# A change to a kernel

A Trainium2 kernel in raw Bass. Each change is traced through the code before it is run; then its result is given, and at the end why.

## The inputs

From the reference program:

~~~python
kernel_name = 'mk_xattn_ffn_d1_seqx_r8_4426e5'
~~~

The reference program's inputs, by name, type and shape:

~~~text
x: float32 [64, 128, 128]
ctx_1024: float32 [64, 120, 128]
mask_BxS2_bf0: bool [64, 120]
L0_xattn_Wq: float32 [128, 128]
L0_xattn_bq: float32 [128]
L0_xattn_Wk: float32 [128, 128]
L0_xattn_bk: float32 [128]
L0_xattn_Wv: float32 [128, 128]
L0_xattn_bv: float32 [128]
L0_xattn_Wo: float32 [128, 128]
L0_xattn_bo: float32 [128]
L0_ffn_Wr: float32 [8, 128]
L0_ffn_W1: float32 [8, 128, 512]
L0_ffn_b1: float32 [8, 512]
L0_ffn_W2: float32 [8, 512, 128]
L0_ffn_b2: float32 [8, 128]
~~~

## The kernel

This version passes the check below. Parts that the changes do not touch are left out, as marked.

~~~python
from contextlib import ExitStack
import concourse.bass as bass
from concourse import mybir
F32 = mybir.dt.float32
F32R = mybir.dt.float32r
U32 = mybir.dt.uint32
I32 = mybir.dt.int32
BF16 = mybir.dt.bfloat16
ALU = mybir.AluOpType
ACT = mybir.ActivationFunctionType
AX = mybir.AxisListType
P = 128
MASKED = -float(2**100)
EPS = 1e-5
class At:
# ... lines 16 to 19 left out
        return At(self.quad + n // 4 if n // 4 else self.quad, n % 4)
    def count(self, each, more=0):
# ... lines 22 to 35 stand in the diff
    NTOK = B * S
    TN = TB // P
    NT = (2 * NTOK + E * (TB - 1)) // TB
    REGION = NTOK + TB
    SPARE = E * REGION
# ... lines 41 to 45 left out
    SCALE = float(DH) ** -0.5
    N2 = 2 * S
    K2 = 2 * KL
    NK = N2 + K2
    NP = 6
    ND = 4
    NC = 3
    with ExitStack() as st:
        sb = lambda name, shape, dt=F32: st.enter_context(nc.sbuf_tensor(name, shape, dt))
        sem = lambda name: st.enter_context(nc.semaphore(name))
        two = lambda name: [sem(f"{name}{k}") for k in range(2)]
        four = lambda name: [sem(f"{name}{k}") for k in range(4)]
        xres = sb("xres", [P, B, D])
        x2s = sb("x2s", [P, N2])
        xn = [sb(f"xn{k}", [P, 2, D]) for k in range(2)]
        rows = [sb(f"rows{k}", [P, 2, 2, ROW]) for k in range(4)]
# ... lines 62 to 73 stand in the diff
        ots = [sb(f"ots{k}", [P, G, S]) for k in range(2)]
        rden = sb("rden", [P, G, J])
        on = sb("on", [P, H, DH])
# ... lines 77 to 88 stand in the diff
        wrT = sb("wrT", [P, E])
        stats = sb("stats", [P, 4, 6])
# ... lines 91 to 107 left out
        before = sb("before", [P, E], BF16)
# ... lines 109 to 139 left out
        lead_ofs = sb("lead_ofs", [1, HEAD])
        rest = sb("rest", [1, E])
# ... lines 142 to 162 stand in the diff
        scores = bank[2:4]
        heads = bank[4]
        narrow = bank[5]
        small = bank[6:8]
# ... lines 167 to 175 stand in the diff
            sem(k) for k in ("st_done", "ag_done", "ln_chain", "nt_done", "lnx_done", "ln2_done", "dve_chain"))
# ... lines 177 to 183 stand in the diff
        ot_taken, ott_full, rc_done, on_done = sem("ot_taken"), sem("ott_full"), sem("rc_done"), sem("on_done")
        ont_full, ont_taken, wo_full, x1_done = sem("ont_full"), sem("ont_taken"), sem("wo_full"), sem("x1_done")
        x2t_full, x2t_taken, rl_full, rl_taken = sem("x2t_full"), sem("x2t_taken"), sem("rl_full"), sem("rl_taken")
        top_max, top_sub, top_exp, pick_chain, share_chain, routed = (
            sem(k) for k in ("top_max", "top_sub", "top_exp", "pick_chain", "share_chain", "routed"))
        pos_full, pos_taken, pos_chain, pos_done, kept = (
            sem(k) for k in ("pos_full", "pos_taken", "pos_chain", "pos_done", "kept"))
        scat, rows2 = four("scat"), sem("rows2")
        zrow_done, spare_done, b_in = sem("zrow_done"), sem("spare_done"), sem("b_in")
        wraw_in, wsplit, wsave = two("wraw_in"), sem("wsplit"), two("wsave")
        cnt_full, tables, tails, tail_done, early_full, led = (
            sem(k) for k in ("cnt_full", "tables", "tails", "tail_done", "early_full", "led"))
        x_tile, w1_tile, w2_tile, b_tile, y_out = four("x_tile"), four("w1_tile"), four("w2_tile"), four("b_tile"), four("y_out")
        xt_full, xt_hi, xt_lo, id_done = (sem(k) for k in ("xt_full", "xt_hi", "xt_lo", "id_done"))
        h_full, h_hi, h_val, h_lo = sem("h_full"), sem("h_hi"), sem("h_val"), sem("h_lo")
        yt_full, yt_taken, yr_full, yr_taken = sem("yt_full"), sem("yt_taken"), sem("yr_full"), sem("yr_taken")
        y_in, fin_a, fin_b = [sem(f"y_in{k}") for k in range(4)], sem("fin_a"), sem("fin_b")
        xd = nc.dram_tensor("xd", (SPARE + TB, ROW), F32, kind="Internal").ap()
        yd = nc.dram_tensor("yd", (2 * NTOK, D), F32, kind="Internal").ap()
# ... lines 203 to 208 stand in the diff
        WUNITS = {2 * u: u for u in range(2 * E)}
        def chunk(c):
            return 0 <= c < NCH
# ... lines 212 to 230 left out
        def _(sp):
            def load_x(i):
                a, b = XGROUPS[i]
# ... lines 234 to 290 stand in the diff
            sp.dma_start(bvT[:, :], bv).then_inc(w_in2, 16)
            sp.dma_start(bob[:, :], bo.rearrange("(a n) -> a n", a=1).to_broadcast([P, D])).then_inc(w_in2, 16)
# ... lines 293 to 300 stand in the diff
                if n == -2:
                    sp.dma_start(wrT[:, :], Wr).then_inc(w_in, 16)
                    sp.dma_start(bsb[:, :, :], b12).then_inc(b_in, 16)
                if n == 0:
                    sp.wait_ge(zrow_done, 2)
                    sp.dma_start(xd[SPARE:SPARE + TB, :].rearrange("(p n) w -> p n w", p=P), zrows[:, :, :]).then_inc(spare_done, 16)
                if n >= -1 and n % 4 == 3 and n + 9 < NCH:
# ... lines 308 to 312 left out
                if n + 1 in WUNITS:
# ... lines 314 to 316 left out
                    sp.dma_start(hid[:, u % 2, :], (W1, W2)[u % 2][u // 2]).then_inc(wraw_in[u % 2], 16)
                if chunk(n + 3):
                    spread_high(n + 3)
                if chunk(n + 1):
                    maxima(n + 1)
                if chunk(n + 3):
                    spread_low(n + 3)
                if n - 1 in WUNITS:
                    u = WUNITS[n - 1]
# ... lines 326 to 334 stand in the diff
                sp.wait_ge(wsave[w], 16 * E)
            sp.wait_ge(b_in, 16)
            def expert(t):
                return sp.value_load(tab_e[0:1, bass.ds(t.count(1), 1)], min_val=0, max_val=E - 1)
            def load_w1(f, e):
                sp.dma_start(wtile[f.phase][:, :, 0, :].bitcast(F32),
# ... lines 341 to 345 left out
            def step(t, n):
# ... lines 347 to 350 left out
                def load_rows(f):
                    row = sp.value_load(tab_r[0:1, bass.ds(f.count(1), 1)], min_val=0, max_val=SPARE)
                    sp.dma_start(xrow[f.phase][:, :, :],
                                 xd[bass.ds(row, TB), :].rearrange("(p n) w -> p n w", p=P)).then_inc(x_tile[f.phase], 16)
# ... lines 355 to 357 left out
                if n == -1:
# ... lines 359 to 361 left out
                    routed_to(NCH - 4)
                    load_rows(start[0])
                    second(start[0])
                    first(start[1])
# ... lines 366 to 372 stand in the diff
                    load_rows(start[2])
                    sp.wait_ge(tails, 1)
                    for e in range(E):
                        row = sp.value_load(tab_t[0:1, e:e + 1], min_val=0, max_val=SPARE - TB)
                        sp.dma_start(xd[bass.ds(row, TB), :].rearrange("(p n) w -> p n w", p=P), zrows[:, :, :]).then_inc(tail_done, 16)
# ... lines 378 to 384 left out
                for d in (4,):
                    if has(n, d):
                        f = t + d
                        e = expert(f)
                        row = sp.value_load(tab_r[0:1, bass.ds(f.count(1), 1)], min_val=0, max_val=SPARE)
# ... lines 390 to 412 left out
            def load_y(k, q):
                sp.dma_start(yin[k], yd.rearrange("(t r) d -> t r d", t=P)[:, bass.ds(q * 2 * TN, 2 * TN), :]).then_inc(y_in[k], 16)
            for k in range(NY):
                load_y(k, k)
            with sp.Fori(0, NQ // NY - 1) as it:
                for k in range(NY):
                    sp.wait_ge(fin_b, it * NY + (k + 1))
                    load_y(k, it * NY + (k + NY))
        @block.gpsimd
        def _(pool):
            g = nc.gpsimd
            g.memset(ident[:, :], 0.0).then_inc(ident_done, 1)
            pool.wait_ge(ident_done, 1)
            g.affine_select(out=ident[:, :], in_=ident[:, :], compare_op=ALU.not_equal, fill=1.0, base=0,
# ... lines 427 to 434 stand in the diff
                pool.wait_ge(vs_zero, 2)
# ... lines 436 to 448 left out
                g.iota(idf[:, :], [[2, 2], [1, 2]], base=0, channel_multiplier=2 * B, allow_small_or_imprecise_dtypes=True).then_inc(kept, 1)
                g.iota(thr[:], [[0, E], [TB, NTOK // TB]], base=0, channel_multiplier=0, allow_small_or_imprecise_dtypes=True).then_inc(kept, 1)
                g.iota(tix[:], [[1, NT], [0, E]], base=-HEAD, channel_multiplier=0, allow_small_or_imprecise_dtypes=True).then_inc(kept, 1)
                g.iota(lead_ofs[:], [[TB, HEAD]], base=0, channel_multiplier=0, allow_small_or_imprecise_dtypes=True).then_inc(kept, 1)
                g.iota(jump[:, :, E], [[TB, NT]], base=-HEAD * TB, channel_multiplier=0, allow_small_or_imprecise_dtypes=True).then_inc(kept, 1)
# ... lines 454 to 467 left out
            def root(n):
                i = n + 4
                pool.wait_ge(ag_done, i + 1)
                g.tensor_scalar(ve[:, :], mv[:, :, 1], 1.0, EPS, ALU.mult, ALU.add).then_inc(ln_chain, 1)
# ... lines 472 to 474 left out
                g.tensor_tensor(yy[0][:, :], ve[:, :], ys[0][:, :], ALU.mult).then_inc(ln_chain, 1)
                pool.wait_ge(ln_chain, 6 * i + 3)
                g.tensor_tensor(yy[1][:, :], yy[0][:, :], ys[0][:, :], ALU.mult).then_inc(ln_chain, 1)
                pool.wait_ge(ln_chain, 6 * i + 4)
                g.tensor_scalar(yy[2][:, :], yy[1][:, :], 0.5, -1.5, ALU.mult, ALU.add).then_inc(ln_chain, 1)
                pool.wait_ge(ln_chain, 6 * i + 5)
                g.tensor_tensor(neg[:, :], yy[2][:, :], ys[0][:, :], ALU.mult).then_inc(ln_chain, 1)
# ... lines 482 to 485 left out
                    pool.wait_ge(ln2_done, n - 2)
# ... lines 487 to 493 stand in the diff
                rw = rows[r % 4]
                g.tensor_scalar(rw[:, :, 1, 0:D], rw[:, :, 0, 0:D], 1.0, 0.0, ALU.mult, ALU.add).then_inc(rows2, 1)
                g.tensor_scalar(rw[:, :, :, D:D + 1].bitcast(I32).rearrange("p b k a -> p (b k a)"), idf[:, :], 1.0, 0.0, ALU.mult, ALU.add).then_inc(rows2, 1)
                pool.wait_ge(rows2, 3 * r + 2)
                g.tensor_scalar(idf[:, :], idf[:, :], 1.0, 4.0, ALU.mult, ALU.add).then_inc(rows2, 1)
                pool.wait_ge(rows2, 3 * r + 3)
            def split_weights(u):
                e, w = divmod(u, 2)
# ... lines 502 to 504 left out
                g.tensor_scalar(wsp[:, 0, w, :], hid[:, w, :], 1.0, 0.0, ALU.mult, ALU.add).then_inc(wsplit, 1)
                pool.wait_ge(wsplit, 2 * u + 1)
                g.tensor_tensor(wsp[:, 1, w, :], hid[:, w, :], wsp[:, 0, w, :], ALU.subtract).then_inc(wsplit, 1)
# ... lines 508 to 555 left out
        def _(dve):
# ... lines 557 to 562 left out
            def put(ins):
                chain[0] += 1
                ins.then_inc(dve_chain, 1)
            def settle():
                dve.wait_ge(dve_chain, chain[0])
            def normalise(w):
# ... lines 569 to 573 left out
                v.tensor_tensor(on[:], src[:, :, 0:DH],
                                rden[:].rearrange("p g (j a) -> p (g j) a", a=1).to_broadcast([P, H, DH]),
                                ALU.mult).then_inc(on_done, 1)
            def residual(w):
                dve.wait_ge(wo_full, w + 1)
                dve.wait_ge(xbo_done, w // 2 + 1)
                xb = xres[:, w:w + 1, :].rearrange("p a d -> p (a d)")
# ... lines 581 to 599 stand in the diff
                nsrc = small[1][0:J * G * 2, 0:S]
                v.tensor_scalar(negm[c % 2][:, 0, :], nsrc, -1.0, None, ALU.mult).then_inc(nm_split, 1)
                dve.wait_ge(nm_split, 2 * c + 1)
                v.scalar_tensor_tensor(negm[c % 2][:, 1, :], nsrc, -1.0, negm[c % 2][:, 0, :], ALU.mult, ALU.subtract).then_inc(nm_split, 1)
# ... lines 604 to 714 left out
            def slot(n):
# ... lines 716 to 749 left out
                    choose(n - 3)
# ... lines 751 to 768 stand in the diff
                put(v.memset(ones[:, :], 1.0))
                put(v.memset(before[:, :], 0.0))
            def output_bias():
                dve.wait_ge(w_in2, 32)
                dve.wait_ge(bo_done, 1)
                v.tensor_tensor(bob[:, :], heads[:, 0:D], bob[:, :], ALU.add).then_inc(bo_done, 1)
            def lower_x(t):
                dve.wait_ge(xt_hi, t.count(1, 1))
                v.tensor_tensor(xTl[t.parity], bank[4][:, :], xTh[t.parity], ALU.subtract).then_inc(xt_lo, 1)
            for n in SLOTS:
# ... lines 779 to 786 stand in the diff
                    settle()
            dve.wait_ge(cnt_full, 1)
            counts = small[0][0:1, 0:E]
            v.tensor_tensor(tab_t[:, :], counts, region[0:1, :], ALU.add).then_inc(tails, 1)
            link(v.tensor_tensor(over[:], counts.rearrange("a (e j) -> a e j", j=1).to_broadcast([1, E, NTOK // TB]), thr[:], ALU.is_gt))
            link(v.tensor_reduce(fill[:, :], over[:], op=ALU.add, axis=AX.X))
            link(v.scalar_tensor_tensor(rest[:, :], lead_at[:, 0:E], -float(HEAD), fill[:, :], ALU.mult, ALU.add))
            link(v.tensor_tensor_scan(cum[:, :], rest[:, :], rest[:, :], 0.0, ALU.add, ALU.max))
# ... lines 795 to 802 left out
            v.tensor_scalar(tab_r[:, HEAD:NT], tile_r[:, HEAD:NT], lead_row[:, 0:1], float(SPARE), ALU.add, ALU.min).then_inc(tables, 1)
            lower_x(At(0, 0))
            def lower(t, c):
                dve.wait_ge(h_val, t.count(HC, c + 1))
                v.tensor_tensor(hhl[:, 1, c, :], hid[:, c % 2, :], hhl[:, 0, c, :], ALU.subtract).then_inc(h_lo, 1)
            def step(t, n):
                for c in range(HC):
# ... lines 810 to 813 left out
                    if c == 2 and has(n, -1):
# ... lines 815 to 819 left out
                        v.tensor_tensor(yrow[p.parity][:], bank[6][:, :].rearrange("p (n d) -> p n d", n=TN),
                                        sht[p.phase][:].rearrange("p (n a) -> p n a", a=1).to_broadcast([P, TN, D]), ALU.mult).then_inc(yr_taken, 1)
                if has(n, 0):
# ... lines 823 to 826 left out
                    v.tensor_scalar(yT[:, :], ysum[t.parity][:, :], btile[t.phase][:, HC:HC + 1], None, ALU.add).then_inc(yt_taken, 1)
            tiles(dve, step)
            def combine(k, it):
                q = it * NY + k
                dve.wait_ge(y_in[k], it * 16 + 16)
                for i, done in enumerate((fin_a, fin_b)):
                    if i:
                        dve.wait_ge(fin_a, q + 1)
                    xb = xres[:, bass.ds(q * TN, TN), :]
                    v.tensor_tensor(xb, yin[k].rearrange("p (b i) d -> p b i d", i=2)[:, :, i, :], xb, ALU.add).then_inc(done, 1)
            with dve.Fori(0, NQ // NY) as it:
                for k in range(NY):
                    combine(k, it)
# ... lines 840 to 851 stand in the diff
                i = 8 * c + t
# ... lines 853 to 862 stand in the diff
            def high(c):
                act.wait_ge(pj_full, c + 1)
# ... lines 865 to 873 stand in the diff
                    act.wait_ge(vs_zero, 4)
                if c >= 2:
                    act.wait_ge(pv_done, 2 * (c - 1))
                a.activation(vs[c % 2][:, :, :, 0:DH].rearrange("p b h d -> p (b h) d"),
                             small[0][0:KL, 0:2 * D].rearrange("p (b h d) -> p (b h) d", b=2, h=H), ACT.Copy).then_inc(v_taken, 1)
            def take_heads(w):
# ... lines 880 to 882 left out
                a.activation(ots[w % 2][:].rearrange("p g q -> p (g q)"), heads[:, :], ACT.Copy).then_inc(ot_taken, 1)
            def take_on(w):
# ... lines 885 to 887 left out
                a.activation(onT[:, :], small[1][:, 0:S], ACT.Copy).then_inc(ont_taken, 1)
            def norm_x(n):
# ... lines 890 to 893 left out
                for b in range(2):
                    last = a.activation(xn[f % 2][:, b, :], xres[:, 2 * f + b, :], ACT.Identity,
                                        bias=shift[:, b:b + 1], scale=ys[1][:, b:b + 1])
                last.then_inc(lnx_done, 1)
            def norm_rows(n):
# ... lines 899 to 902 left out
                for b in range(2):
                    last = a.activation(rows[r % 4][:, b, 0, 0:D], xres[:, 2 * r + b, :], ACT.Identity,
                                        bias=shift[:, 2 + b:3 + b], scale=ys[1][:, 2 + b:3 + b])
# ... lines 906 to 945 left out
            def upper_x(t, n, d):
                f = t + d
                act.wait_ge(xt_full, f.count(1, 1))
                if after(n, d, 2):
                    act.wait_ge(h_full, f.count(HC, -HC))
# ... lines 951 to 958 stand in the diff
                f = t + 1
                for c in range(HC):
                    if has(n, 1):
                        if c == 0:
                            act.wait_ge(b_tile[f.phase], f.turns(16))
                        bias = btile[f.phase][:, c:c + 1]
                        act.wait_ge(h_full, f.count(HC, c + 1))
                        a.activation(hhl[:, 0, c, :], bank[c][:, :], ACT.Gelu, bias=bias).then_inc(h_hi, 1)
                        if c >= 2 or n != -1:
                            act.wait_ge(h_lo, f.count(HC, c - 1))
                        a.activation(hid[:, c % 2, :], bank[c][:, :], ACT.Gelu, bias=bias).then_inc(h_val, 1)
# ... lines 970 to 972 left out
            with act.Fori(0, NQ) as q:
                act.wait_ge(fin_b, q + 1)
                act.dma_start(out[:, bass.ds(q * TN, TN), :],
                              xres[:, bass.ds(q * TN, TN), :]).then_inc(out_done, 16)
            act.wait_ge(out_done, 16 * NQ)
        @block.tensor
        def _(pe):
            t_ = nc.tensor
# ... lines 981 to 1031 left out
            def turn_on(w):
# ... lines 1033 to 1040 left out
                t_.transpose(small[1][:, 0:S], on[:].rearrange("p h d -> p (h d)"), ident[:, :]).then_inc(ont_full, 1)
            def project_out(w):
                c, b = divmod(w, 2)
                pe.wait_ge(ont_taken, w + 1)
# ... lines 1045 to 1073 stand in the diff
                if w == 0:
                    pe.wait_ge(bo_done, 2)
                else:
                    pe.wait_ge(ot_taken, w)
                if b == 0:
                    pe.wait_ge(v_taken, c + 1)
# ... lines 1080 to 1086 stand in the diff
                if chunk(c - 2):
                    pe.wait_ge(ont_taken, 2 * (c - 2) + 1)
                else:
                    pe.wait_ge(hx_done, c + 3)
                t_.transpose(small[1][0:J * G * 2, 0:S], mx[c % 2][:].rearrange("p j g b -> p (j g b)"), ident[:, :]).then_inc(nm_full, 1)
            def turn_rows(r):
                pe.wait_ge(ln2_done, r + 1)
                pe.wait_ge(on_done, min(2 * (r + 2) + 1, 2 * NCH))
# ... lines 1095 to 1099 left out
            def logits(r):
                pe.wait_ge(x2t_taken, r + 1)
                if chunk(r + 6):
                    pe.wait_ge(lo_done, 2 * (r + 6) + 2)
# ... lines 1104 to 1111 left out
            def earlier(r):
                pe.wait_ge(pick_chain, 4 * r + 4)
                pe.wait_ge(rl_taken, r + 1)
                for b in range(2):
                    dst = narrow[:, pos_at.start + b * E:pos_at.start + (b + 1) * E]
                    t_.matmul(dst, tri[:, :], taken[:, b, :], start=True, stop=False)
                    last = t_.matmul(dst, ones[:, :], before[:, :], start=False, stop=b == 0)
                    if b:
                        last = t_.matmul(dst, ones[:, :], taken[:, 0, :], start=False, stop=True)
# ... lines 1121 to 1131 stand in the diff
                    output_bias()
                if chunk(n - 3):
                    turn_rows(n - 3)
                if chunk(n + 3):
# ... lines 1136 to 1171 stand in the diff
                    pe.wait_ge(pos_chain, 3 * (n - 4) + 1)
                    t_.matmul(wide[0][:, 0:E], ones[:, :], before[:, :], start=True, stop=True).then_inc(early_full, 1)
# ... lines 1174 to 1183 left out
            pe.wait_ge(pos_chain, 3 * NCH - 2)
            pe.wait_ge(x2t_taken, NCH)
            t_.matmul(small[0][:, 0:E], ones[:, :], before[:, :], start=True, stop=True).then_inc(cnt_full, 1)
            turn_x(At(-1, 3), -1, 1)
            def step(t, n):
                for c in range(HC):
# ... lines 1190 to 1203 left out
                    if has(n, 1):
# ... lines 1205 to 1213 left out
                        t_.matmul(bank[c][:, :], w[:, 1, 0, cs], xh, start=False, stop=True).then_inc(h_full, 1)
# ... lines 1215 to 1227 left out
def laid_out(inputs):
    import numpy as np
    a = {name: np.asarray(value) for name, value in inputs.items()}
    E, HID, D = a['L0_ffn_W2'].shape
    b1 = a['L0_ffn_b1'].reshape(E, HID // P, P).transpose(2, 0, 1)
    cols = np.arange(D).reshape(4, 4, 8).transpose(1, 2, 0).reshape(D)
    b2 = a['L0_ffn_b2'].T.reshape(D, E, 1)
# ... lines 1235 to 1241 stand in the diff
        'Wo': a['L0_xattn_Wo'], 'bo': a['L0_xattn_bo'],
        'Wr': a['L0_ffn_Wr'].T,
        'W1': a['L0_ffn_W1'], 'b12': np.concatenate([b1, b2], axis=2),
        'W2': a['L0_ffn_W2'].reshape(E, HID // P, P, D).transpose(0, 2, 1, 3).reshape(E, P, HID // P * D),
    }
def kernel(**inputs):
# ... lines 1248 to 1257 left out
    B, S, D = inputs["x"].shape
# ... lines 1259 to 1262 left out
~~~

## The check

Each version is built for the chip and then run in the instruction-level simulator with its race detector on. The run must end, and the outputs must be finite and agree with the reference within bounds. A version can fail by a data race, a semaphore race, a deadlock, NaN or inf, wrong values, a read of memory that it has not written, or a refusal by the build. The simulator fills memory that was never written with NaN and refuses most reads of bytes that still belong to an earlier tile.

## Change 1, to the kernel above

~~~diff
--- before.py
+++ after.py
@@ -22,14 +22,14 @@
         return self.quad * (4 * each) + (self.phase * each + more)
     def turns(self, each, more=0):
         return self.quad * each + (each + more)
-def moe_attention(nc, x, ctx, mask, maskT, Wq, Wk, bqk, Wv, bv, Wo, bo, Wr, W1, b12, W2, out):
+def moe_attention(nc, x, ctx, mask, Wq, Wk, bqk, Wv, bv, Wo, bo, Wr, W1, b12, W2, out):
     S, B, D = x.shape
     KL = ctx.shape[2]
     E, _, HID = W1.shape
     H, DH = 16, 8
     G, J = 4, 4
     R = 32
-    NHI, NLO, MSK = 3, 7, 11
+    MSK, NLO, NHI = 11, 15, 31
     NCH = B // 2
     HC = HID // P
     TB = 512
@@ -62,12 +62,11 @@
         ctxr = [sb(f"ctxr{k}", [P, 2, K2]) for k in range(NC)]
         xT = [sb(f"xT{k}", [P, N2]) for k in range(2)]
         comp = sb("comp", [P, 2 * NK], F32R)
-        dense = [sb(f"dense{k}", [P, G, NK], F32R) for k in range(ND)]
-        qb = [sb(f"qb{k}", [P, J, G, N2], F32R) for k in range(2)]
-        kb = [sb(f"kb{k}", [P, J, G, K2], F32R) for k in range(2)]
+        dq = [sb(f"dq{k}", [P, G, N2], F32R) for k in range(ND)]
+        dk = [sb(f"dk{k}", [P, G, K2], F32R) for k in range(ND)]
         vs_all = [sb(f"vs{k}", [P, 2, H, R]) for k in range(2)]
         vs = [v[0:KL] for v in vs_all]
-        pt_all = [sb(f"pt{k}", [P, J, S]) for k in range(NP)]
+        pt_all = [sb(f"pt{k}", [P, G, S]) for k in range(NP)]
         pt = [p[0:KL] for p in pt_all]
         mx = [sb(f"mx{k}", [P, J, G, 2]) for k in range(2)]
         negm = [sb(f"negm{k}", [J * G * 2, 2, S], F32R) for k in range(2)]
@@ -77,12 +76,11 @@
         onT = sb("onT", [P, S])
         wraw = sb("wraw", [P, 4, D])
         bias_qk = sb("bias_qk", [P, 2])
-        ones_k = sb("ones_k", [P, 1])
+        pad_q = sb("pad_q", [P, 1])
+        pad_k = [sb(f"pad_k{i}", [P, 1]) for i in range(3)]
         masku = sb("masku", [B, KL], mask.dtype)
         maskf = sb("maskf", [B, KL], F32R)
         maskg = sb("maskg", [B, KL])
-        maskuT = sb("maskuT", [KL, B], mask.dtype)
-        mcol = sb("mcol", [KL, B])
         bvT = sb("bvT", [P, P])
         bob = sb("bob", [P, D])
         ident = sb("ident", [P, P])
@@ -142,21 +140,20 @@
         bsb = sb("bsb", [P, E, HC + 1])
         wsp = sb("wsp", [P, 2, 2, HID], F32R)
         hid = sb("hid", [P, 2, HID])
+        wt = sb("wt", [P, 4, 2, 2, HID], F32R)
+        xThl = sb("xThl", [P, 2, 2, TB], F32R)
+        hhl = sb("hhl", [P, 2, HC, TB], F32R)
         btile = [sb(f"btile{k}", [P, HC + 1]) for k in range(4)]
         idt = [sb(f"idt{k}", [P, TN], I32) for k in range(4)]
         sht = [sb(f"sht{k}", [P, TN]) for k in range(4)]
         flat = lambda t, spec: t[:].rearrange(f"{spec} -> p ({spec[2:]})")
-        kflat = [flat(kb[k], "p j g n") for k in range(2)]
-        qflat = flat(qb[1], "p j g n")
-        wtile = [w.rearrange("p (k w n) -> p k w n", k=2, w=2) for w in
-                 (kflat[0][:, 0:4 * HID], kflat[1][:, 0:4 * HID], qflat[:, 0:4 * HID], qflat[:, 4 * HID:8 * HID])]
-        xTh, xTl = ([kflat[k][:, 4 * HID + i * TB:4 * HID + (i + 1) * TB] for k in range(2)] for i in range(2))
-        hhl = flat(qb[0], "p j g n").rearrange("p (k c t) -> p k c t", k=2, c=HC)
+        wtile = [wt[:, k] for k in range(4)]
+        xTh, xTl = ([xThl[:, k, i, :] for k in range(2)] for i in range(2))
         xrow = [rows[k][:].rearrange("p a b w -> p (a b) w") for k in range(4)]
         yT = flat(ots[0], "p g q")
         yrow = [vs_all[0][:, k].rearrange("p h r -> p (h r)").rearrange("p (n d) -> p n d", n=TN) for k in range(2)]
         NY = 4
-        ybuf = flat(qb[1], "p j g n").bitcast(F32).rearrange("p (k r d) -> p k r d", k=NY, r=2 * TN)
+        ybuf = wt[:, 2:4].rearrange("p a k w n -> p (a k w n)").bitcast(F32).rearrange("p (k r d) -> p k r d", k=NY, r=2 * TN)
         yin = [ybuf[:, k] for k in range(NY)]
         bank = [st.enter_context(nc.psum_tensor(f"bank{k}", [P, 512], F32)) for k in range(8)]
         wide = bank[0:2]
@@ -167,9 +164,9 @@
         ysum = (bank[5], bank[7])
         rl_at, pos_at = slice(S, S + 2 * E), slice(S + 2 * E, S + 4 * E)
         w_in, w_in2, wqk_in, bias_in = (sem(k) for k in ("w_in", "w_in2", "wqk_in", "bias_in"))
-        dense_set, kb_zero, qb_zero, pad_set = sem("dense_set"), sem("kb_zero"), sem("qb_zero"), sem("pad_set")
+        dense_set, pad_set = sem("dense_set"), sem("pad_set")
         x_in, ctx_in = four("x_in"), [sem(f"ctx_in{k}") for k in range(NC)]
-        mask_in, mask_f, mask_dram, mcol_done = sem("mask_in"), sem("mask_f"), sem("mask_dram"), sem("mcol_done")
+        mask_in, mask_f, mask_dram = sem("mask_in"), sem("mask_f"), sem("mask_dram")
         mask_row = two("mask_row")
         ident_done, bo_done, half_done, vs_zero = sem("ident_done"), sem("bo_done"), sem("half_done"), sem("vs_zero")
         st_done, ag_done, ln_chain, nt_done, lnx_done, ln2_done, dve_chain = (
@@ -177,7 +174,7 @@
         tx_full, hx_done, pj_full, hi_done, lo_done, xbo_done = (
             sem(k) for k in ("tx_full", "hx_done", "pj_full", "hi_done", "lo_done", "xbo_done"))
         w_full, w_free = sem("w_full"), sem("w_free")
-        dn_in, qblk, kblk, kfirst, mrow = two("dn_in"), two("qblk"), two("kblk"), two("kfirst"), two("mrow")
+        dn_in, cleared, mrow = two("dn_in"), two("cleared"), two("mrow")
         v_full, v_taken = sem("v_full"), sem("v_taken")
         nm_full, nm_split = sem("nm_full"), sem("nm_split")
         b_full, exp_done, pv_done = sem("b_full"), sem("exp_done"), sem("pv_done")
@@ -203,6 +200,7 @@
         wd = nc.dram_tensor("wd", (E, P, 4 * HID), F32R, kind="Internal").ap()
         maskd = nc.dram_tensor("maskd", (B, KL), F32R, kind="Internal").ap()
         out_done = sem("out_done")
+        QLO, KHI, QHI, KLO = slice(0, N2), slice(N2, NK), slice(NK, NK + N2), slice(NK + N2, 2 * NK)
         SLOTS = range(-4, NCH + 4)
         XGROUPS = [(0, 1), (1, 2), (2, 4)] + [(a, a + 4) for a in range(4, NCH, 4)]
         XGROUP = {c: i for i, (a, b) in enumerate(XGROUPS) for c in range(a, b)}
@@ -234,57 +232,41 @@
                 sp.dma_start(xres[:, 2 * a:2 * b, :], x[:, 2 * a:2 * b, :]).then_inc(x_in[i % 4], 16)
             def load_ctx(p):
                 sp.dma_start(ctxr[p % NC][:, :, :], ctx[:, 4 * p:4 * p + 4, :].rearrange("d (c b) k -> d c (b k)", c=2)).then_inc(ctx_in[p % NC], 16)
-            def spread_high(c):
-                d = dense[c % ND][:]
+            def prepare(c):
                 if c < ND:
                     sp.wait_ge(dense_set, 2 * (c + 1))
                 else:
                     sp.wait_ge(b_full, 8 * (c - ND + 1))
-                sp.wait_ge(hi_done, 2 * c + 1)
-                sp.dma_start(d[2::4, :, 0:N2].bitcast(F32), comp[:, NK:NK + N2].bitcast(F32)).then_inc(dn_in[c % 2], 16)
-                sp.wait_ge(hi_done, 2 * c + 2)
-                sp.dma_start(d[2::4, :, N2:NK].bitcast(F32), comp[:, N2:NK].bitcast(F32)).then_inc(dn_in[c % 2], 16)
-            def spread_low(c):
-                d = dense[c % ND][:]
-                sp.wait_ge(lo_done, 2 * c + 1)
-                sp.dma_start(d[0::4, :, :].bitcast(F32), comp[:, 0:NK].bitcast(F32)).then_inc(dn_in[c % 2], 16)
-                sp.wait_ge(lo_done, 2 * c + 2)
-                sp.dma_start(d[1::4, :, :].bitcast(F32), comp[:, NK:2 * NK].bitcast(F32)).then_inc(dn_in[c % 2], 16)
-            def key_blocks(c):
-                if c < 2:
-                    sp.wait_ge(kb_zero, c + 1)
-                else:
-                    sp.wait_ge(w_full, 8 * (c - 1))
-                sp.wait_ge(dn_in[c % 2], 64 * (c // 2 + 1))
-                for j in range(J):
-                    sp.dma_start(kb[c % 2][R * j:R * j + R, j, :, :].bitcast(F32),
-                                 dense[c % ND][R * j:R * j + R, :, N2:NK].bitcast(F32)).then_inc((kblk if j else kfirst)[c % 2], 16)
-            def mask_rows(c):
+                    sp.dma_start(dq[c % ND][NLO::16].rearrange("x g n -> x (g n)").bitcast(F32),
+                                 dq[c % ND][3::16].rearrange("x g n -> x (g n)").bitcast(F32)).then_inc(cleared[c % 2], 16)
                 if c == 0:
                     sp.wait_ge(mask_dram, 16)
-                sp.wait_ge(kfirst[c % 2], 16 * (c // 2 + 1))
-                sp.dma_start(kb[c % 2][MSK:MSK + 1].rearrange("a j g n -> a (j g) n").bitcast(F32),
-                             maskd.bitcast(F32)[2 * c:2 * c + 2, :].rearrange("(a g b) k -> a g (b k)", a=1, g=1).to_broadcast([1, G * J, K2])).then_inc(mask_row[c % 2], 16)
-            def query_blocks(c):
-                if c < 2:
-                    sp.wait_ge(qb_zero, c + 1)
-                else:
-                    sp.wait_ge(b_full, 8 * (c - 1))
-                for j in range(J):
-                    sp.dma_start(qb[c % 2][R * j:R * j + R, j, :, :].bitcast(F32),
-                                 dense[c % ND][R * j:R * j + R, :, 0:N2].bitcast(F32)).then_inc(qblk[c % 2], 16)
+                sp.dma_start(dk[c % ND][MSK::R].rearrange("j g n -> j g n").bitcast(F32),
+                             maskd.bitcast(F32)[2 * c:2 * c + 2, :].rearrange("(a g b) k -> a g (b k)", a=1, g=1).to_broadcast([J, G, K2])).then_inc(mask_row[c % 2], 16)
+            def rows_of(t, c, term):
+                return t[c % ND][:][term::4].bitcast(F32)
+            def spread_high(c):
+                sp.wait_ge(hi_done, 2 * c + 1)
+                for term in (1, 2):
+                    sp.dma_start(rows_of(dq, c, term), comp[:, QHI].bitcast(F32)).then_inc(dn_in[c % 2], 16)
+                sp.wait_ge(hi_done, 2 * c + 2)
+                for term in (0, 2):
+                    sp.dma_start(rows_of(dk, c, term), comp[:, KHI].bitcast(F32)).then_inc(dn_in[c % 2], 16)
+            def spread_low(c):
+                sp.wait_ge(lo_done, 2 * c + 1)
+                sp.dma_start(rows_of(dq, c, 0), comp[:, QLO].bitcast(F32)).then_inc(dn_in[c % 2], 16)
+                sp.wait_ge(lo_done, 2 * c + 2)
+                sp.dma_start(rows_of(dk, c, 1), comp[:, KLO].bitcast(F32)).then_inc(dn_in[c % 2], 16)
             def maxima(c):
                 sp.wait_ge(nm_split, 2 * c + 2)
-                sp.wait_ge(qblk[c % 2], 64 * (c // 2 + 1))
                 for half, row in ((0, NHI), (1, NLO)):
-                    sp.dma_start(qb[c % 2][row:row + 1].rearrange("a j g (b q) -> a (j g b) q", b=2).bitcast(F32),
+                    sp.dma_start(dq[c % ND][row::R].rearrange("j g (b q) -> j (g b) q", b=2).bitcast(F32),
                                  negm[c % 2][:, half, :].bitcast(F32)).then_inc(mrow[c % 2], 16)
             load_x(0)
             load_ctx(0)
             sp.dma_start(bias_qk[:, :], bqk).then_inc(bias_in, 16)
             load_x(1)
             sp.dma_start(masku[:, :], mask).then_inc(mask_in, 16)
-            sp.dma_start(maskuT[:, :], maskT).then_inc(mask_in, 16)
             load_x(2)
             for k, w in ((2, Wv), (3, Wo)):
                 sp.dma_start(wraw[:, k, :], w).then_inc(w_in, 16)
@@ -293,8 +275,8 @@
             sp.wait_ge(mask_f, 1)
             sp.dma_start(maskd.bitcast(F32), maskf[:, :].bitcast(F32)).then_inc(mask_dram, 16)
             def slot(n):
-                if chunk(n + 1):
-                    query_blocks(n + 1)
+                if chunk(n + 3):
+                    prepare(n + 3)
                 if n == -3:
                     load_x(3)
                     load_ctx(1)
@@ -326,9 +308,6 @@
                     sp.wait_ge(wsplit, 2 * u + 2)
                     sp.dma_start(wd[u // 2].rearrange("p (k w n) -> p k w n", k=2, w=2)[:, :, u % 2, :].bitcast(F32),
                                  wsp[:, :, u % 2, :].bitcast(F32)).then_inc(wsave[u % 2], 16)
-                if chunk(n + 3):
-                    key_blocks(n + 3)
-                    mask_rows(n + 3)
             for n in SLOTS:
                 slot(n)
             for w in range(2):
@@ -366,7 +345,6 @@
                     second(start[1])
                     routed_to(NCH - 3)
                     load_rows(start[1])
-                    sp.wait_ge(b_full, 8 * NCH)
                     first(start[2])
                     second(start[2])
                     routed_to(NCH - 2)
@@ -427,8 +405,8 @@
                             pattern=[[-1, P]], channel_multiplier=1).then_inc(ident_done, 1)
             g.memset(minus_half[:, :], -0.5).then_inc(half_done, 1)
             def pads(k):
-                g.tensor_copy(dense[k][:, :, 0:N2], ident[:, MSK:MSK + 1].rearrange("p (g a) -> p g a", g=1).to_broadcast([P, G, N2])).then_inc(dense_set, 1)
-                g.tensor_copy(dense[k][:, :, N2:NK], ones_k[:, :].rearrange("p (g a) -> p g a", g=1).to_broadcast([P, G, K2])).then_inc(dense_set, 1)
+                g.tensor_copy(dq[k][:], pad_q[:, :].rearrange("p (g a) -> p g a", g=1).to_broadcast([P, G, N2])).then_inc(dense_set, 1)
+                g.tensor_copy(dk[k][:], pad_k[2][:, :].rearrange("p (g a) -> p g a", g=1).to_broadcast([P, G, K2])).then_inc(dense_set, 1)
             def set_up():
                 for k in range(2):
                     g.memset(vs[k][:], 0.0).then_inc(vs_zero, 1)
@@ -487,7 +465,7 @@
                 g.tensor_scalar(ys[1][:, :], neg[:, :], -1.0, 0.0, ALU.mult, ALU.add)
                 g.tensor_tensor(shift[:, :], mv[:, :, 0], neg[:, :], ALU.mult).then_inc(nt_done, 1)
             pool.wait_ge(half_done, 1)
-            pool.wait_ge(pad_set, 1)
+            pool.wait_ge(pad_set, 4)
             pads(0)
             def copy_rows(r):
                 pool.wait_ge(ln2_done, r + 1)
@@ -581,19 +559,19 @@
                 v.tensor_tensor(xb, small[1][:, 0:D], xb, ALU.add).then_inc(x1_done, 1)
             def low(c):
                 dve.wait_ge(hi_done, 2 * c + 2)
-                for i, (at, to) in enumerate(((slice(0, N2), 0), (slice(N2, NK), NK + N2))):
-                    hi = comp[:, NK:NK + N2] if i == 0 else comp[:, N2:NK]
-                    v.scalar_tensor_tensor(comp[:, to:to + at.stop - at.start], narrow[:, at], bias_qk[:, i:i + 1], hi,
-                                           ALU.add, ALU.subtract).then_inc(lo_done, 1)
+                v.scalar_tensor_tensor(comp[:, QLO], narrow[:, 0:N2], bias_qk[:, 0:1], comp[:, QHI],
+                                       ALU.add, ALU.subtract).then_inc(lo_done, 1)
+                v.scalar_tensor_tensor(comp[:, KLO], narrow[:, N2:NK], bias_qk[:, 1:2], comp[:, KHI],
+                                       ALU.add, ALU.subtract).then_inc(lo_done, 1)
             def best(c, u):
                 if not chunk(c):
                     return
-                b, gg = divmod(u, G)
+                b, j = divmod(u, J)
                 m = 8 * c + u
                 dve.wait_ge(w_full, m + 1)
                 if u == 0:
                     dve.wait_ge(nm_full, max(c - 1, 0))
-                v.tensor_reduce(mx[c % 2][:, :, gg, b], wide[m % 2][:, 0:J * KL].rearrange("p (j k) -> p j k", j=J),
+                v.tensor_reduce(mx[c % 2][:, j, :, b], wide[m % 2][:, 0:G * KL].rearrange("p (g k) -> p g k", g=G),
                                 op=ALU.max, axis=AX.X).then_inc(w_free, 1)
             def minus_max(c):
                 dve.wait_ge(nm_full, c + 1)
@@ -751,18 +729,19 @@
                 if n - 4 == NCH - 1 - EARLY:
                     early_lead()
             dve.wait_ge(ident_done, 2)
-            v.tensor_tensor(ones_k[:, :], ident[:, NHI:NHI + 1], ident[:, NLO:NLO + 1], ALU.add).then_inc(pad_set, 1)
+            v.tensor_reduce(pad_q[:, :], ident[:, MSK::R], op=ALU.add, axis=AX.X).then_inc(pad_set, 1)
+            v.tensor_reduce(pad_k[0][:, :], ident[:, NHI::R], op=ALU.add, axis=AX.X).then_inc(pad_set, 1)
+            v.tensor_reduce(pad_k[1][:, :], ident[:, NLO::R], op=ALU.add, axis=AX.X).then_inc(pad_set, 1)
+            dve.wait_ge(pad_set, 3)
+            v.tensor_tensor(pad_k[2][:, :], pad_k[0][:, :], pad_k[1][:, :], ALU.add).then_inc(pad_set, 1)
             put(v.memset(mv[:], 1.0))
             put(v.memset(lead_at[:], 0.0))
             link(v.memset(stats[:], 1.0))
-            v.memset(flat(kb[0], "p j g n").bitcast(F32), 0.0).then_inc(kb_zero, 1)
             def masks():
-                dve.wait_ge(mask_in, 32)
+                dve.wait_ge(mask_in, 16)
                 put(v.tensor_copy(maskg[:, :], masku[:, :]))
-                put(v.tensor_copy(mcol[:, :], maskuT[:, :]))
                 settle()
                 v.tensor_scalar(maskf[:, :], maskg[:, :], MASKED, None, ALU.mult).then_inc(mask_f, 1)
-                v.tensor_scalar(mcol[:, :], mcol[:, :], MASKED * SCALE, None, ALU.mult).then_inc(mcol_done, 1)
             def router_weights():
                 dve.wait_ge(kept, 13)
                 put(v.tensor_copy(tri[:, :], trif[:, :]))
@@ -779,8 +758,6 @@
                 slot(n)
                 if n == -4:
                     masks()
-                if n == -3:
-                    v.memset(flat(kb[1], "p j g n").bitcast(F32), 0.0).then_inc(kb_zero, 1)
                 if n == -2:
                     router_weights()
                     output_bias()
@@ -840,12 +817,9 @@
         @block.scalar
         def _(act):
             a = nc.scalar
-            def clear(blocks):
-                a.activation(flat(blocks, "p j g n"), ident[:, P - 1:P].to_broadcast([P, J * G * N2]), ACT.Copy, scale=0.0).then_inc(qb_zero, 1)
             for k, w in ((0, Wq), (1, Wk)):
                 act.dma_start(wraw[:, k, :], w).then_inc(wqk_in, 16)
             act.wait_ge(ident_done, 2)
-            clear(qb[0])
             def exponential(c, t):
                 if not chunk(c):
                     return
@@ -853,10 +827,7 @@
                 act.wait_ge(b_full, i + 1)
                 if i >= NP:
                     act.wait_ge(pv_done, (i - NP) // 4 + 1)
-                if i == 0:
-                    act.wait_ge(mcol_done, 1)
-                a.activation(pt[i % NP][:].rearrange("p j q -> p (j q)"), scores[t % 2][0:KL, :], ACT.Exp,
-                             bias=mcol[:, 2 * c + t // G:2 * c + t // G + 1], scale=SCALE).then_inc(exp_done, 1)
+                a.activation(pt[i % NP][:].rearrange("p g q -> p (g q)"), scores[t % 2][0:KL, :], ACT.Exp, scale=SCALE).then_inc(exp_done, 1)
             def take_x(f):
                 act.wait_ge(tx_full, f + 1)
                 a.activation(xT[f % 2][:, :], small[1][:, 0:N2], ACT.Copy).then_inc(hx_done, 1)
@@ -865,9 +836,9 @@
                 if c == 0:
                     act.wait_ge(bias_in, 16)
                 else:
-                    act.wait_ge(dn_in[(c - 1) % 2], 64 * ((c - 1) // 2 + 1))
-                a.activation(comp[:, NK:NK + N2], narrow[:, 0:N2], ACT.Identity, bias=bias_qk[:, 0:1]).then_inc(hi_done, 1)
-                a.activation(comp[:, N2:NK], narrow[:, N2:NK], ACT.Identity, bias=bias_qk[:, 1:2]).then_inc(hi_done, 1)
+                    act.wait_ge(dn_in[(c - 1) % 2], 96 * ((c - 1) // 2 + 1))
+                a.activation(comp[:, QHI], narrow[:, 0:N2], ACT.Identity, bias=bias_qk[:, 0:1]).then_inc(hi_done, 1)
+                a.activation(comp[:, KHI], narrow[:, N2:NK], ACT.Identity, bias=bias_qk[:, 1:2]).then_inc(hi_done, 1)
             def take_values(c):
                 act.wait_ge(v_full, c + 1)
                 if c == 0:
@@ -951,8 +922,6 @@
                 a.activation(xTh[f.parity], bank[4][:, :], ACT.Copy).then_inc(xt_hi, 1)
             for n in SLOTS:
                 slot(n)
-                if n == -2:
-                    clear(qb[1])
             upper_x(At(-1, 3), -1, 1)
             a.activation(warm[:, :], ident[0:1, 0:1], ACT.Gelu)
             def step(t, n):
@@ -1045,29 +1014,41 @@
                 if b == 0 and chunk(c + 2):
                     pe.wait_ge(nm_split, 2 * (c + 2) + 2)
                 t_.matmul(small[1][:, 0:D], onT[:, :], wraw[:, 3, :], start=True, stop=True).then_inc(wo_full, 1)
-            def by_query(c, u):
+            def by_query(c, p):
                 if not chunk(c):
                     return
-                b, g = divmod(u, G)
-                if u == 0:
-                    pe.wait_ge(kblk[c % 2], 48 * (c // 2 + 1))
+                b, half = divmod(p, 2)
+                if p == 0:
+                    pe.wait_ge(dn_in[c % 2], 96 * (c // 2 + 1))
                     pe.wait_ge(mask_row[c % 2], 16 * (c // 2 + 1))
-                m = 8 * c + u
-                if m >= 2:
-                    pe.wait_ge(w_free, m - 1)
-                t_.matmul(wide[m % 2][:, 0:J * KL].rearrange("p (j k) -> p j k", j=J), dense[c % ND][:, g, b * S:(b + 1) * S],
-                          kb[c % 2][:, :, g, b * KL:(b + 1) * KL], start=True, stop=True).then_inc(w_full, 1)
-            def by_key(c, t):
+                    if c >= ND:
+                        pe.wait_ge(cleared[c % 2], 16 * (c // 2 - 1))
+                m = 8 * c + 2 * p
+                if m:
+                    pe.wait_ge(w_free, m)
+                for g in range(G):
+                    for k in range(2):
+                        j = 2 * half + k
+                        last = t_.matmul(wide[k][:, g * KL:(g + 1) * KL], dq[c % ND][R * j:R * j + R, g, b * S:(b + 1) * S],
+                                         dk[c % ND][R * j:R * j + R, g, b * KL:(b + 1) * KL], start=True, stop=True, tile_position=(R * j, 0))
+                        if g == G - 1:
+                            last.then_inc(w_full, 1)
+            def by_key(c, p):
                 if not chunk(c):
                     return
-                b, g = divmod(t, G)
-                i = 8 * c + t
-                if t == 0:
+                b, half = divmod(p, 2)
+                if p == 0:
                     pe.wait_ge(mrow[c % 2], 32 * (c // 2 + 1))
-                if i >= 2:
-                    pe.wait_ge(exp_done, i - 1)
-                t_.matmul(scores[t % 2][0:KL, :].rearrange("p (j q) -> p j q", j=J), dense[c % ND][:, g, N2 + b * KL:N2 + (b + 1) * KL],
-                          qb[c % 2][:, :, g, b * S:(b + 1) * S], start=True, stop=True).then_inc(b_full, 1)
+                i = 8 * c + 2 * p
+                if i:
+                    pe.wait_ge(exp_done, i)
+                for g in range(G):
+                    for k in range(2):
+                        j = 2 * half + k
+                        last = t_.matmul(scores[k][0:KL, g * S:(g + 1) * S], dk[c % ND][R * j:R * j + R, g, b * KL:(b + 1) * KL],
+                                         dq[c % ND][R * j:R * j + R, g, b * S:(b + 1) * S], start=True, stop=True, tile_position=(R * j, 0))
+                        if g == G - 1:
+                            last.then_inc(b_full, 1)
             def weigh(w):
                 c, b = divmod(w, 2)
                 pe.wait_ge(exp_done, 4 * w + 4)
@@ -1080,7 +1061,7 @@
                 for g in range(G):
                     for j in range(J):
                         last = t_.matmul(heads[R * j:R * j + R, g * S:(g + 1) * S], vs[c % 2][:, b, G * g + j, :],
-                                         pt[(4 * w + g) % NP][:, j, :], start=True, stop=True, tile_position=(0, R * j))
+                                         pt[(4 * w + j) % NP][:, g, :], start=True, stop=True, tile_position=(0, R * j))
                 last.then_inc(pv_done, 1)
             def turn_maxima(c):
                 pe.wait_ge(w_free, 8 * c + 8)
@@ -1121,11 +1102,9 @@
                 last.then_inc(pos_full, 1)
             def slot(n):
                 by_key(n, 0)
-                by_query(n + 1, 4)
                 if chunk(n - 2):
                     project_out(2 * n - 3)
-                by_key(n, 1)
-                by_query(n + 1, 5)
+                by_query(n + 1, 2)
                 if chunk(n - 1):
                     weigh(2 * n - 1)
                 if n == -1:
@@ -1136,36 +1115,30 @@
                     turn_chunk(n + 3)
                 if chunk(n - 4):
                     earlier(n - 4)
-                by_key(n, 2)
-                by_query(n + 1, 6)
+                by_key(n, 1)
+                by_query(n + 1, 3)
                 if chunk(n - 1):
                     turn_on(2 * n - 2)
-                by_key(n, 3)
-                by_query(n + 1, 7)
                 if chunk(n + 3):
                     project(n + 3)
                 if chunk(n - 1):
                     turn_heads(2 * n - 1)
-                by_key(n, 4)
-                by_query(n + 2, 0)
+                by_key(n, 2)
                 if chunk(n + 1):
                     turn_maxima(n + 1)
+                by_query(n + 2, 0)
                 if chunk(n):
                     weigh(2 * n)
-                by_key(n, 5)
-                by_query(n + 2, 1)
                 if chunk(n - 1):
                     project_out(2 * n - 2)
                 if chunk(n + 1):
                     values(n + 1)
-                by_key(n, 6)
-                by_query(n + 2, 2)
+                by_key(n, 3)
+                by_query(n + 2, 1)
                 if chunk(n - 1):
                     turn_on(2 * n - 1)
                 if chunk(n - 3):
                     logits(n - 3)
-                by_key(n, 7)
-                by_query(n + 2, 3)
                 if chunk(n):
                     turn_heads(2 * n)
                 if n - 4 == NCH - 1 - EARLY:
@@ -1235,7 +1208,7 @@
     return {
         'x': a['x'].transpose(1, 0, 2),
         'ctx': a['ctx_1024'].transpose(2, 0, 1),
-        'mask': a['mask_BxS2_bf0'], 'maskT': a['mask_BxS2_bf0'].T,
+        'mask': a['mask_BxS2_bf0'],
         'Wq': a['L0_xattn_Wq'][:, cols], 'Wk': a['L0_xattn_Wk'][:, cols],
         'bqk': np.stack([a['L0_xattn_bq'][cols], a['L0_xattn_bk'][cols]], axis=1),
         'Wv': a['L0_xattn_Wv'], 'bv': np.repeat(a['L0_xattn_bv'].reshape(D, 1), P, axis=1),
~~~

### Trace

1. Hunks in order.
 - Signature: maskT goes. MSK, NLO, NHI become 11, 15, 31.
 - Buffers: dense, qb and kb become dq[4] and dk[4]; pt is [P,G,S]; ones_k, maskuT and mcol go; pad_q and pad_k[3] come; wt, xThl and hhl get their own space, and ybuf sits on wt[2:4].
 - Semaphores: kb_zero, qb_zero, qblk, kblk, kfirst and mcol_done go; cleared[2] comes.
 - SP: `prepare(n + 3)` at the slot's head writes the clear rows and the mask row. The spreads are six DMAs. key_blocks, mask_rows, query_blocks and the late b_full wait go.
 - Pool and DVE: pads; `best` indexed by j; memsets removed.
 - ACT: clears and the exp bias go; `high` waits 96.
 - PE: by_query and by_key become row tiles, in pairs; the slot order changes.

2. Row layout. `cols` puts head 4g+j, channel dh at partition 32j+4dh+g. The spread to `[term::4]` sends it to row 32j+4dh+term, group g. Query terms are lo, hi, hi and key terms hi, lo, hi: the products are lo·hi, hi·lo and hi·hi. Rows 3 mod 4 are spare, and 11, 15 and 31 all qualify. The contraction over rows R*j..R*j+31 is one head, so the algebra holds.

3. Pads. pad_q is 1 at 11, 43, 75 and 107; pad_k[2] is 1 at the 15s and 31s. In by_query, row 11 adds the mask and rows 15 and 31 add 0·1. In by_key, rows 15 and 31 carry the negated maximum, and the mask enters again through row 11. Dropping `bias=mcol` therefore loses nothing. The sum of pad_k[0] and pad_k[1] waits `pad_set, 3`, and Pool waits 4: closed.

4. Does a stale maximum from chunk c-4 spoil by_query(c)? The clear copies `[3::16]` (rows 3, 19, ...) to `[15::16]` (rows 15, 31, ...). The sources keep pad_q's 0. by_query waits cleared 16*(c//2-1): c=4 and c=5 need 16, c=6 needs 32, one DMA each. The clear follows `b_full, 8 * (c - ND + 1)`, when by_key(c-4) has finished. Closed.

5. Row tiles and banks. Within a pair, k=0 writes wide[0] from rows 64*half and k=1 writes wide[1] from the next 32 rows. Two different row tiles never share a bank inside a pair, which the Trainium skill's PSUM page warns about. The next pair waits w_free ≥ m, so both banks have been read. `best` uses m%2 = j%2 = k and waits m+1; matmuls finish in program order, so the increment on the last k=0 matmul covers wide[0]. scores goes the same way with exp_done ≥ i. Every group is one start=True matmul, so clearing bits costs nothing.

6. pt ring. Tile i=4w+j sits in pt[i%6], and weigh reads `pt[(4 * w + j) % NP][:, g, :]` with vs head 4g+j: matched. Could the pairs deadlock? by_key(n,3) needs exp_done 8n+6; exp 8n+5 needs pv_done 2n, from weigh(2n-1) earlier in the slot. exp 8n+6 needs weigh(2n), which stands before by_key(n,3). No cycle on those lines. The DVE and ACT slot bodies are left out, so their interleaving cannot be checked.

7. Maxima. dst `[row::R]` as j (g b) q matches negm's j g b order. nm_split follows w_free 8c+8, so by_query(c) has read those rows. The mrow pair for c+2 follows by_query(c+2,3) in slot c+1, after by_key(c,0) waited. Fine.

8. dn_in: 4+2 DMAs make 96. Can increments of c+2 meet c's wait? high(c+1) waits all 96 of c before c+2 is projected, so no.

9. mask_row has one DMA per chunk, parity-shared, and by_query(c,0) waits `mask_row[c % 2], 16 * (c // 2 + 1)`. Must by_query(c,0) have passed before the DMA of c+2 is issued? Formerly key_blocks(c+2) waited `w_full, 8 * (c + 1)`, all of by_query(c), then mask_rows followed. That wait is gone. For c+2 ≥ 4 the new wait is b_full 8(c-1), by_key(c-2) complete. In slot n=c-2, by_query(n+2,0) precedes by_key(n,3) on PE, so the order stands.

10. For c+2 = 2 prepare takes the branch `sp.wait_ge(dense_set, 2 * (c + 1))`: Pool's 6 only. SP issues mask DMA 0 in slot -3 and mask DMA 2 at the head of slot -1. Its waits between are hi_done 1 to 4 and lo_done 1 to 4. hi_done 4 comes from project(1), in PE slot -2; by_query(0,0) stands later in that slot. high(1) waits dn_in[0], not mask_row. maxima(0), which would imply by_query(0), stands after prepare(2). So on these lines mask DMA 2 can be in flight while PE waits mask_row[0] ≥ 16.

11. Does the queue order the two DMAs? The Trainium skill's DMA page says completion is not FIFO per issuing engine, and that two in-flight DMAs sharing a semaphore can fill each other's count. So 16 can be met by shares of both.

12. Another closing path: lo_done 4 is DVE's low(1). If DVE's left-out slot put best(0,0) before low(1), w_full would order it. dense_set 6 depends on where Pool calls pads(2), also left out. PE issues project(n+3) before by_query(n+2,0), and no printed line makes low wait for it. Chunk 3 is alike: maxima(0) needs turn_maxima(0), now placed before by_query(1,0) in slot -1, so mask_row[1] is open too.

13. Space: with HID=512 and S=128, as the views suggest, wt is 32 KiB, xThl 8 KiB and hhl 16 KiB, 56 KiB in all. qb gave 32 KiB and kb at least 24 KiB, with mcol and maskuT also gone. The removed b_full wait guarded wtile[2] lying on qb[1]; wt is now separate. Both close.

14. Weighing: arithmetic, banks, clear rows and space hold. The fault that the printed lines support is mask_row for the first four chunks, where only dense_set gates the second DMA of each parity. A semaphore race is forecast; left-out DVE or Pool order could still close it.

Verdict before the run: it fails with a semaphore race (chance of passing: 33 in 100).

### Result

The version failed with a semaphore race.

~~~text
SemaphoreRace: SP (I-94) increments semaphore 116:mask_row0 from 16 to 32 and is not ordered after PE (I-9536)'s wait for it >= 16, which can be met by SP (I-66) (incremented it to 16) and also by this update: on hardware the wait may pass after either.
~~~

## Trying a fix

Step 10 found it: SP's I-66 is mask DMA 0, I-94 mask DMA 2, and PE's I-9536 the wait in by_query(0,0). The repair needs a count per dk slot: its next DMA already waits for by_key of the slot's previous chunk. This also covers mask_row[1], step 12.

~~~diff
--- before.py
+++ after.py
@@ -168,5 +168,5 @@
         x_in, ctx_in = four("x_in"), [sem(f"ctx_in{k}") for k in range(NC)]
         mask_in, mask_f, mask_dram = sem("mask_in"), sem("mask_f"), sem("mask_dram")
-        mask_row = two("mask_row")
+        mask_row = four("mask_row")
         ident_done, bo_done, half_done, vs_zero = sem("ident_done"), sem("bo_done"), sem("half_done"), sem("vs_zero")
         st_done, ag_done, ln_chain, nt_done, lnx_done, ln2_done, dve_chain = (
@@ -243,5 +243,5 @@
                     sp.wait_ge(mask_dram, 16)
                 sp.dma_start(dk[c % ND][MSK::R].rearrange("j g n -> j g n").bitcast(F32),
-                             maskd.bitcast(F32)[2 * c:2 * c + 2, :].rearrange("(a g b) k -> a g (b k)", a=1, g=1).to_broadcast([J, G, K2])).then_inc(mask_row[c % 2], 16)
+                             maskd.bitcast(F32)[2 * c:2 * c + 2, :].rearrange("(a g b) k -> a g (b k)", a=1, g=1).to_broadcast([J, G, K2])).then_inc(mask_row[c % ND], 16)
             def rows_of(t, c, term):
                 return t[c % ND][:][term::4].bitcast(F32)
@@ -1021,5 +1021,5 @@
                 if p == 0:
                     pe.wait_ge(dn_in[c % 2], 96 * (c // 2 + 1))
-                    pe.wait_ge(mask_row[c % 2], 16 * (c // 2 + 1))
+                    pe.wait_ge(mask_row[c % ND], 16 * (c // ND + 1))
                     if c >= ND:
                         pe.wait_ge(cleared[c % 2], 16 * (c // 2 - 1))
~~~

Chunks 0 to 3 now use separate semaphores. Chunk c+4 increments chunk c's only after b_full 8*(c+1), which follows PE's mask wait, so both parities close. Two semaphores are added where more were removed. The cleared and dn_in counts are ordered as they stand. The remaining risk is a hidden fault in the new pairing, most likely in the left-out DVE or ACT slot bodies. Chance of passing: 84 in 100.

The patched version passed the check.

The run confirms the patch, which was not run on a chip. It cures the fault: no increment for chunk c+4 can meet chunk c's wait, and no added wait gives up an overlap. The two semaphores of `mask_row[2:4]` are the cost. The cause's "needs a count per dk slot" is too strong: an added wait ordering chunks 2 and 3's mask DMAs after PE's waits would also close it. The printed lines show no further place to mend.

## Why change 1 failed

An increment beyond a wait's count is safe if it is ordered after the wait, or after the increments that the wait counted. It races only when ordered after neither. The message states the case where both updates can meet the wait.

Before the change, `key_blocks(c)` waited `w_full, 8 * (c - 1)` ahead of `mask_rows(c)`, which put each later mask DMA of a parity behind the earlier chunk's `by_query`.

The Trainium skill's DMA page says early completions of a second DMA can fill the first one's count. What this version does on a chip is not run.

The trace in hindsight. The forecast was right. Steps 9 to 11 decided it.

Step 10's "Its waits between are hi_done 1 to 4 and lo_done 1 to 4" omits `prepare(1)`'s `dense_set` 4, which comes between too, and orders nothing after PE's wait.

Step 8 holds by its own reason: `high(c+1)` waits for all 96 of chunk c, so the increments of c+2 come after the increments that PE's wait counted.

Step 12's doubts about left-out DVE and Pool lines are settled for mask_row0: the run found no such order. Its mask_row[1] case is not named by the message; the patched version gives those chunks separate semaphores as well. The interleaving of DVE and ACT that step 6 could not see did not deadlock in the patched version.

To carry over. When a change replaces a consumer-progress wait ahead of a DMA with a one-time setup wait, check the first reuse of each shared semaphore: its increment must be ordered after the consumer's earlier wait, or after the increments that this wait counted.
